# A change to a kernel

A Trainium2 kernel in Tile for eight cores. Each change is traced through the code before it is run; then its result is given, and at the end why.

## The inputs

From the reference program:

~~~python
kernel_name = 'mk_conv_preact_d2_conv_nhwc768_28efdd'
~~~

The reference program's inputs, by name, type and shape, before any split over the cores:

~~~text
x: bfloat16 [4, 32, 32, 768]
L0_conv_Wqkv: bfloat16 [768, 2304]
L0_conv_Wproj: bfloat16 [768, 768]
L0_conv_bproj: bfloat16 [768]
L0_conv_rel_pos_h: bfloat16 [63, 64]
L0_conv_rel_pos_w: bfloat16 [63, 64]
L1_conv_qkv_w: bfloat16 [768, 2304]
L1_conv_qkv_b: bfloat16 [2304]
L1_conv_proj_w: bfloat16 [768, 768]
L1_conv_proj_b: bfloat16 [768]
L1_conv_rel_pos_h: bfloat16 [95, 64]
L1_conv_rel_pos_w: bfloat16 [95, 64]
~~~

## The kernel

This version passes the check below.

~~~python
import concourse.bass as bass
import concourse.tile as tile
from concourse import mybir
BF = mybir.dt.bfloat16
HF = mybir.dt.float16
F32 = mybir.dt.float32
AF = mybir.ActivationFunctionType
OP = mybir.AluOpType
AX = mybir.AxisListType
GROUPS = [list(range(8))]
NSYNC = mybir.DependencyInfo(mybir.DependencyClass.NoSync, mybir.DependencyReason.DATA)
XW = 768 + 4
def input_shard_spec():
    return {}
def kernel(tc, ins, outs):
    nc = tc.nc
    x = ins["x"].rearrange("b h w c -> b (h w) c")
    out = outs[0].rearrange("b h w c -> b (h w) c")
    V, S, G, T, SP = nc.vector, nc.scalar, nc.gpsimd, nc.tensor, nc.sync
    pid = SP.partition_id()
    hsel = pid // 4
    gsel = pid % 4
    from contextlib import ExitStack
    es = ExitStack()
    with es:
        P = lambda name, bufs=1: es.enter_context(tc.sbuf_pool(name=name, bufs=bufs))
        cst = P("cst")
        xin = P("xin", 4)
        xtp = P("xtp", 2)
        big = P("big", 2)
        one = P("one", 1)
        pp = P("pp", 6)
        sm = P("sm", 4)
        ps_s = es.enter_context(tc.psum_pool(name="ps_s", bufs=2))
        ps_o = es.enter_context(tc.psum_pool(name="ps_o", bufs=2))
        ps_m = es.enter_context(tc.psum_pool(name="ps_m", bufs=2))
        ident = cst.tile([128, 128], BF, name="ident")
        G.memset(ident[:], 0.0)
        G.affine_select(out=ident[:], in_=ident[:], compare_op=OP.not_equal, fill=1.0,
                        base=0, pattern=[[-1, 128]], channel_multiplier=1)
        identh = cst.tile([128, 128], HF, name="identh")
        V.tensor_copy(identh[:], ident[:])
        anti = cst.tile([128, 32], BF, name="anti")
        G.memset(anti[:], 0.0)
        for b in range(4):
            sl = anti[32 * b:32 * b + 32, :]
            G.affine_select(out=sl, in_=sl, compare_op=OP.not_equal, fill=1.0,
                            base=-31, pattern=[[1, 32]], channel_multiplier=1)
        gm = cst.tile([128, 128], F32, name="gm")
        G.memset(gm[:], 0.25)
        gmv = gm[:].rearrange("p (g r) -> p g r", r=4)
        G.affine_select(out=gmv, in_=gmv, compare_op=OP.is_ge, fill=0.0, base=0,
                        pattern=[[-4, 32], [0, 4]], channel_multiplier=1)
        G.affine_select(out=gmv, in_=gmv, compare_op=OP.is_ge, fill=0.0, base=3,
                        pattern=[[4, 32], [0, 4]], channel_multiplier=-1)
        mhalf = cst.tile([128, 1], F32, name="mhalf")
        G.memset(mhalf[:], -0.5)
        kx = [[cst.tile([128, 1024], HF, name=f"kx{b}{j}") for j in range(3)] for b in range(2)]
        vx = [cst.tile([128, 8, 3, 65], HF, name=f"vx{b}") for b in range(2)]
        def load_x(step):
            ts = []
            for t in range(4):
                tl = xin.tile([128, 2, 768], BF, name="xtok")
                SP.dma_start(out=tl[:], in_=x[bass.ds(hsel * 2 + step, 1), t * 256:(t + 1) * 256, :]
                             .rearrange("b (a p) c -> (b p) a c", p=128))
                ts.append(tl)
            return ts
        def load_w(layer, w):
            wq = cst.tile([128, 6, 576], BF, name=f"wq{layer}", tag="wq")
            wv = w.rearrange("(p j) n -> p j n", j=6)
            for d, o, n in ((0, 0, 192), (192, 768 + 128, 64), (256, 768, 128), (384, 1536, 192)):
                SP.dma_start(out=wq[:, :, d:d + n], in_=wv[:, :, bass.ds(gsel * 192 + o, n)])
            return wq
        xts = {0: load_x(0)}
        wq0 = load_w(0, ins["L0_conv_Wqkv"])
        def load_rel(layer, rh, rw):
            rt = []
            for nm, r in (("h", rh), ("w", rw)):
                st = cst.tile([63, 64], BF, name=f"rst{layer}{nm}")
                S.dma_start(out=st[:], in_=r[0:63, :])
                tr = cst.tile([128, 64], BF, name=f"rt{layer}{nm}")
                rt.append((st, tr))
            return rt
        def make_rel(rt):
            for st, tr in rt:
                pt = ps_m.tile([128, 64], BF, name="m")
                for o in (0, 64):
                    T.transpose(pt[o:o + 64, 0:63], st[:], ident[0:63, 0:63])
                V.tensor_copy(tr[:, 0:63], pt[:, 0:63])
            return [tr for _, tr in rt]
        rt0 = load_rel(0, ins["L0_conv_rel_pos_h"], ins["L0_conv_rel_pos_w"])
        rt1 = load_rel(1, ins["L1_conv_rel_pos_h"], ins["L1_conv_rel_pos_w"])
        bp0h = cst.tile([128, 6], BF, name="bp0h")
        S.dma_start(out=bp0h[:], in_=ins["L0_conv_bproj"].rearrange("(p j) -> p j", j=6))
        for b in range(2):
            for j in range(3):
                base = 64 if j != 1 else 0
                kh = kx[b][j][base:base + 32, :].rearrange("p (h w) -> p h w", h=32)
                kw = kx[b][j][base + 32:base + 64, :].rearrange("p (h w) -> p h w", h=32)
                G.tensor_copy(kh, anti[base:base + 32, :].unsqueeze(2).to_broadcast([32, 32, 32]))
                G.tensor_copy(kw, anti[base + 32:base + 64, :].unsqueeze(1).to_broadcast([32, 32, 32]))
            G.memset(vx[b][:, :, :, 64:65], 1.0)
        bb = ins["L1_conv_qkv_b"][:]
        bvh = cst.tile([128, 6], BF, name="bvh")
        pbr = cst.tile([1, 768], BF, name="pbr")
        b1h = cst.tile([128, 3], BF, name="b1h")
        b1 = cst.tile([128, 3], F32, name="b1")
        bp0 = cst.tile([128, 6], F32, name="bp0")
        ones = cst.tile([1, 128], BF, name="ones")
        bvr = cst.tile([128, 6, 128], BF, name="bvr")
        bout = cst.tile([128, 768], F32, name="bout")
        wp0 = cst.tile([128, 6, 768], BF, name="wp0", tag="wp")
        xres = [[cst.tile([128, 768], BF, name=f"xres{s}{i}") for i in range(2)] for s in range(2)]
        def load_rest():
            SP.dma_start(out=wp0[:], in_=ins["L0_conv_Wproj"].rearrange("(c p) n -> p c n", p=128))
            V.tensor_copy(bp0[:], bp0h[:])
            for s in range(2):
                for i in range(2):
                    SP.dma_start(out=xres[s][i][:], in_=x[2 * i + s].rearrange("(q s p) c -> q s p c", s=8, p=16)
                                 [:, bass.ds(pid, 1), :, :])
            col = lambda o, n: bb[bass.ds(gsel * 192 + o, n)].unsqueeze(1)
            SP.dma_start(out=b1h[:, 0:1], in_=col(0, 128))
            SP.dma_start(out=b1h[0:64, 1:2], in_=col(128, 64))
            SP.dma_start(out=b1h[64:128, 1:2], in_=col(768 + 128, 64))
            SP.dma_start(out=b1h[:, 2:3], in_=col(768, 128))
            SP.dma_start(out=bvh[:], in_=bb[1536:2304].rearrange("(c p) -> p c", p=128))
            SP.dma_start(out=pbr[:], in_=ins["L1_conv_proj_b"][:].unsqueeze(0))
            V.tensor_copy(b1[:], b1h[:])
            V.memset(ones[:], 1.0)
            V.tensor_copy(bvr[:], bvh[:].unsqueeze(2).to_broadcast([128, 6, 128]))
        def make_bout():
            for n in range(2):
                pt = ps_m.tile([128, 512], F32, name="m")
                for c in range(6):
                    T.matmul(pt[:, 0:384], bvr[:, c, :], wp1[:, c, n * 384:n * 384 + 384],
                             start=(c == 0), stop=False)
                T.matmul(pt[:, 0:384], ones[:], pbr[:, n * 384:n * 384 + 384], start=False, stop=True)
                V.tensor_copy(bout[:, n * 384:n * 384 + 384], pt[:, 0:384])
        def gn_coeffs(me):
            pt = ps_m.tile([128, 2], F32, name="m")
            T.matmul(pt[:], gm[:], me, start=True, stop=True)
            g = sm.tile([128, 2], F32, name="gg")
            V.tensor_copy(g[:], pt[:])
            var = sm.tile([128, 1], F32, name="gvar")
            V.scalar_tensor_tensor(var[:], g[:, 0:1], g[:, 0:1], g[:, 1:2], OP.mult, OP.subtract)
            V.tensor_scalar(var[:], var[:], -1.0, 1e-5, OP.mult, OP.add)
            rs = sm.tile([128, 2], F32, name="grs")
            G.tensor_tensor(rs[:, 0:1], var[:], mhalf[:], OP.pow)
            V.tensor_scalar(rs[:, 1:2], g[:, 0:1], rs[:, 0:1], -1.0, OP.mult, OP.mult)
            return rs
        def to_e2(ag):
            V.scalar_tensor_tensor(ag[:, 1:2], ag[:, 0:1], ag[:, 0:1], ag[:, 1:2], OP.mult, OP.add)
        def prep0(step, res):
            xT = one.tile([128, 6, 1024], BF, name="xT", tag="shr")
            st = sm.tile([128, 16, 6], F32, name="bnst")
            for t in range(8):
                pt = ps_m.tile([128, 6, 128], BF, name="m")
                tv = xts[step][t // 2][:, t % 2, :].rearrange("q (p j) -> q p j", j=6)
                for j in range(6):
                    T.transpose(pt[:, j, :], tv[:, :, j], ident[:])
                ts = slice(t * 128, t * 128 + 128)
                S.copy(xT[:, :, ts], pt[:])
                for hh in range(2):
                    V.bn_stats(st[:, 2 * t + hh, :], xT[:, 3 * hh:3 * hh + 3, ts])
                yield 700
            ag = sm.tile([128, 2], F32, name="bnag")
            V.bn_aggr(ag[:], st[:].rearrange("p a b -> p (a b)"))
            to_e2(ag)
            rs = gn_coeffs(ag[:])
            xn = xtp.tile([128, 6, 1024], HF, name="xn")
            for j in range(6):
                V.tensor_scalar(xn[:, j, :], xT[:, j, :], rs[:, 0:1], rs[:, 1:2], OP.mult, OP.add)
            res["xn"] = xn
            yield 0
        def prep1(xr, res):
            me8 = xr[:, :, 768:XW].bitcast(F32)
            me = sm.tile([128, 2], F32, name="me")
            V.tensor_reduce(me[:], me8.rearrange("p r k -> p k r"), axis=AX.X, op=OP.add)
            rs = gn_coeffs(me[:])
            xn = xtp.tile([128, 6, 1024], HF, name="xn")
            for j in range(6):
                V.tensor_scalar(xn[:, j, :].rearrange("p (q r s) -> p q r s", q=8, r=8),
                                xr[:, :, j * 128:(j + 1) * 128].rearrange("p r (q s) -> p q r s", q=8),
                                rs[:, 0:1], rs[:, 1:2], OP.mult, OP.add)
            res["xn"] = xn
            yield 0
        def qkv(slot, wq, bias, rel, res, both=False):
            xn = res["xn"]
            q = big.tile([128, 3, 1024], HF, name="qx")
            k0, k1, k2 = kx[slot]
            turn = [0]
            def copy(on_act, dst, src, bcol=None, sc=None):
                if on_act:
                    if bcol is None:
                        S.activation(dst, src, AF.Copy, scale=1.0 if sc is None else sc)
                    else:
                        S.activation(dst, src, AF.Identity, bias=bcol, scale=1.0 if sc is None else sc)
                elif bcol is None:
                    if sc is None:
                        V.tensor_copy(dst, src)
                    else:
                        V.tensor_scalar(dst, src, sc, None, OP.mult)
                elif sc is None:
                    V.tensor_scalar(dst, src, bcol, None, OP.add)
                else:
                    V.tensor_scalar(dst, src, bcol, sc, OP.add, OP.mult)
            def act_turn():
                turn[0] += 1
                return both and turn[0] % 2 == 1
            def proj(c0, hf, evs):
                pt = ps_m.tile([128, 512], F32, name="m")
                for j in range(6):
                    T.matmul(pt[:], wq[:, j, c0:c0 + 128], xn[:, j, hf * 512:hf * 512 + 512],
                             start=(j == 0), stop=(j == 5))
                oa = act_turn() and bias is None
                for dst, p0, p1, col, sc in evs:
                    copy(oa, dst, pt[p0:p1, :], None if bias is None else bias[p0:p1, col:col + 1], sc)
                return 1600
            def vtile(t):
                pt = ps_m.tile([128, 192], F32, name="m")
                for j in range(6):
                    T.matmul(pt[:], xn[:, j, t * 128:(t + 1) * 128], wq[:, j, 384:576], start=(j == 0), stop=(j == 5))
                copy(act_turn(), vx[slot][:, t, :, 0:64], pt[:].rearrange("p (h d) -> p h d", h=3))
                return 620
            hsl = lambda hf: slice(hf * 512, hf * 512 + 512)
            for hf in range(2):
                hs = hsl(hf)
                yield proj(0, hf, [(q[0:64, 0, hs], 0, 64, 0, None), (q[64:128, 2, hs], 64, 128, 0, None)])
            for hf in range(2):
                hs = hsl(hf)
                yield proj(128, hf, [(q[0:64, 1, hs], 0, 64, 1, None), (k2[0:64, hs], 64, 128, 1, 0.125)])
            rh, rw = rel
            def rel_e(b):
                pe = ps_m.tile([128, 2, 256], F32, name="m")
                for i in range(8):
                    a = 8 * b + i
                    T.matmul(pe[64:96, :, i * 32:i * 32 + 32], rh[0:64, a:a + 32],
                             q[0:64, 0:2, a * 32:a * 32 + 32], start=True, stop=True, skip_group_check=True)
                    T.matmul(pe[96:128, :, i * 32:i * 32 + 32], rw[0:64, a:a + 32],
                             q[0:64, 0:2, a::32], start=True, stop=True, skip_group_check=True)
                oa = act_turn()
                copy(oa, q[64:96, 0:2, b * 256:b * 256 + 256], pe[64:96, :, :])
                for e in range(2):
                    copy(oa, q[96:128, e, :].rearrange("p (h w) -> p w h", w=32)[:, 8 * b:8 * b + 8, :],
                         pe[96:128, e, :].rearrange("p (w h) -> p w h", w=8))
                return 900
            def rel_o(c):
                po = ps_m.tile([128, 512], F32, name="m")
                for i in range(16):
                    a = 16 * c + i
                    T.matmul(po[0:32, i * 32:i * 32 + 32], rh[64:128, a:a + 32],
                             q[64:128, 2, a * 32:a * 32 + 32], start=True, stop=True, skip_group_check=True)
                    T.matmul(po[32:64, i * 32:i * 32 + 32], rw[64:128, a:a + 32],
                             q[64:128, 2, a::32], start=True, stop=True, skip_group_check=True)
                oa = act_turn()
                copy(oa, q[0:32, 2, c * 512:c * 512 + 512], po[0:32, :])
                copy(oa, q[32:64, 2, :].rearrange("p (h w) -> p w h", w=32)[:, 16 * c:16 * c + 16, :],
                     po[32:64, :].rearrange("p (w h) -> p w h", h=32))
                return 900
            yield rel_e(0)
            yield proj(256, 0, [(k0[0:64, hsl(0)], 0, 64, 2, 0.125), (k1[64:128, hsl(0)], 64, 128, 2, 0.125)])
            yield rel_e(1)
            yield proj(256, 1, [(k0[0:64, hsl(1)], 0, 64, 2, 0.125), (k1[64:128, hsl(1)], 64, 128, 2, 0.125)])
            yield rel_e(2)
            yield vtile(0)
            yield vtile(1)
            yield rel_e(3)
            yield vtile(2)
            yield vtile(3)
            yield rel_o(0)
            yield vtile(4)
            yield vtile(5)
            yield rel_o(1)
            yield vtile(6)
            yield vtile(7)
            res["q"] = q
        def attention(slot, q, fill=None, hook=None):
            on = big.tile([128, 8, 192], HF, name="on")
            units = [(hf, head, kp) for hf in range(2) for head in range(3) for kp in range(4)]
            sps = {}
            def scores(n):
                hf, head, kp = units[n]
                qi = (0, 2, 1)[head]
                sp = ps_s.tile([128, 2, 512], F32, name="s")
                for u in range(2):
                    kt = 2 * kp + u
                    T.matmul(sp[:, u, :], kx[slot][head][:, kt * 128:kt * 128 + 128],
                             q[:, qi, hf * 512:hf * 512 + 512], start=True, stop=True)
                sps[n] = sp
            st = dict(until=0, quota=0.0, owed=0.0)
            def filler(n):
                if fill is None or n < st["until"]:
                    return
                st["owed"] += st["quota"]
                while st["owed"] >= 0:
                    c = next(fill, None)
                    if c is None:
                        return
                    if isinstance(c, tuple):
                        st["until"], st["quota"] = c
                        if n < st["until"]:
                            st["owed"] = 0.0
                            return
                    else:
                        st["owed"] -= c
            scores(0)
            scores(1)
            po = first = None
            for n, (hf, head, kp) in enumerate(units):
                if kp == 0:
                    po = ps_o.tile([128, 4, 65], F32, name="o")
                pr = pp.tile([128, 2, 512], BF, name="pr")
                S.activation(pr[:], sps.pop(n)[:], AF.Exp)
                if n + 2 < 24:
                    scores(n + 2)
                filler(n)
                for u in range(2):
                    kt = 2 * kp + u
                    for qs in range(4):
                        m = T.matmul(po[:, qs, :], pr[:, u, qs * 128:qs * 128 + 128],
                                     vx[slot][:, kt, head, :],
                                     start=(kt == 0 and qs == 0), stop=(kt == 7), skip_group_check=True)
                        if kt == 0:
                            if qs == 0:
                                first = m
                            else:
                                tc.add_manual_dep(m.ins, first.ins.name, NSYNC, reason="bank clear first")
                if kp == 3:
                    rc = sm.tile([128, 4, 1], F32, name="rc")
                    V.reciprocal(rc[:], po[:, :, 64:65])
                    V.tensor_tensor(on[:, 4 * hf:4 * hf + 4, head * 64:head * 64 + 64], po[:, :, 0:64],
                                    rc[:].to_broadcast([128, 4, 64]), OP.mult)
                    if head == 2 and hook is not None:
                        hook(on, hf)
            for c in (fill or ()):
                pass
            return on
        def a2a(src, dst, pattern):
            with tc.collective(replica_groups=GROUPS, shared_outs=[dst], sems=1) as cc:
                inc = cc.remote_dma_broadcast_einops(dst, src, remote_sem=cc.sems[0], rearrange=pattern)
                cc.wait_inc(cc.sems[0], inc, acquire=[dst])
        x1own = [cst.tile([128, 6, 2, 2, 64], HF, name=f"x1own{s}") for s in range(2)]
        def send0(on):
            onr = big.tile([128, 8, 192], HF, name="onr")
            a2a(on[:], onr[:], "R (S p) q f -> S (q p) R f")
            return onr
        def finish0(step, onr, res):
            oT = big.tile([128, 6, 2, 128], HF, name="oT")
            for i in range(2):
                src = onr[:, 4 * i:4 * i + 4, :].rearrange("p r f -> p (r f)")
                pt = ps_m.tile([128, 6, 128], HF, name="m")
                for c in range(6):
                    T.transpose(pt[:, c, :], src[:, c * 128:c * 128 + 128], identh[:])
                V.tensor_copy(oT[:, :, i, :], pt[:])
                yield 500
            wpv = wp0[:].rearrange("p c (q j) -> p c q j", j=6)
            for j in range(6):
                pt = ps_m.tile([128, 2, 128], F32, name="m")
                for c in range(6):
                    T.matmul(pt[:], wpv[:, c, :, j], oT[:, c, :, :], start=(c == 0), stop=(c == 5),
                             skip_group_check=True)
                    if c == 0:
                        for i in range(2):
                            T.matmul(pt[:, i, :], xres[step][i][:].rearrange("q (p j) -> q p j", j=6)[:, :, j],
                                     ident[:], start=False, stop=False, skip_group_check=True)
                V.tensor_scalar(x1own[step][:, j].rearrange("p h i t -> p i h t"),
                                pt[:].rearrange("p i (h t) -> p i h t", h=2), bp0[:, j:j + 1], None, OP.add)
                yield 950
            xsi = one.tile([128, 8, XW], mybir.dt.uint16, name="xs", tag="xs")
            xs = xsi[:].bitcast(HF)
            for i in range(2):
                src = x1own[step][:, :, :, i, :].rearrange("p j h t -> p (j h) t")
                V.tensor_copy(xs[:, 4 * i:4 * i + 4, 0:768].rearrange("p r (a t) -> p r a t", t=64),
                              src.unsqueeze(1).to_broadcast([128, 4, 12, 64]))
                st = sm.tile([128, 2, 6], F32, name="bnst1")
                for hh in range(2):
                    V.bn_stats(st[:, hh, :], src[:, 6 * hh:6 * hh + 6, :])
                ag = sm.tile([128, 2], F32, name="bnag")
                V.bn_aggr(ag[:], st[:].rearrange("p a b -> p (a b)"))
                to_e2(ag)
                V.tensor_scalar(xs[:, 4 * i:4 * i + 4, 768:XW].bitcast(F32),
                                ag[:].unsqueeze(1).to_broadcast([128, 4, 2]), 0.125, None, OP.mult)
            xri = big.tile([128, 8, XW], mybir.dt.uint16, name="xr")
            a2a(xsi[:], xri[:], "R p S f -> S p R f")
            res["xr"] = xri[:].bitcast(HF)
            yield 0
        def send1(on, hf):
            onr = big.tile([64, 8, 192], HF, name="onr1")
            a2a(on[:, 4 * hf:4 * hf + 4, :], onr[:], "R (S p) q f -> S (q p) R f")
            return onr
        def finish1(step, hf, onr):
            oT = big.tile([128, 6, 128], HF, name="oT1")
            pt = ps_m.tile([128, 6, 128], HF, name="m")
            for i in range(2):
                src = onr[:, 4 * i:4 * i + 4, :].rearrange("p r f -> p (r f)")
                for c in range(6):
                    T.transpose(pt[:, c, 64 * i:64 * i + 64], src[:, c * 128:c * 128 + 128], identh[0:64, 0:64])
            V.tensor_copy(oT[:], pt[:])
            yield 900
            y = big.tile([128, 768], BF, name="y")
            for n in range(2):
                pt = ps_m.tile([128, 384], F32, name="m")
                pv = pt[:].rearrange("q (p j) -> q p j", j=6)
                for c in range(6):
                    T.matmul(pt[:], oT[:, c, :], wp1[:, c, n * 384:n * 384 + 384], start=(c == 0),
                             stop=(c == 5), skip_group_check=True)
                    if c == 0:
                        for j in range(6):
                            T.matmul(pv[:, :, j], x1own[step][:, j, hf, :, :].rearrange("p i t -> p (i t)"),
                                     identh[:, 64 * n:64 * n + 64], start=False, stop=False, skip_group_check=True)
                V.tensor_tensor(y[:, n * 384:n * 384 + 384], pt[:], bout[:, n * 384:n * 384 + 384], OP.add)
                yield 1600
            yr = one.tile([128, 8, 768], BF, name="yr", tag=("shr", "xs")[hf])
            with tc.collective(replica_groups=GROUPS, shared_outs=[yr[:]], sems=1) as cc:
                inc = cc.remote_dma_broadcast_einops(yr[:], y[:], remote_sem=cc.sems[0], repeat="R p c -> S p R c")
                cc.wait_inc(cc.sems[0], inc, acquire=[yr[:]])
            for i in range(2):
                dst = out[2 * i + step].rearrange("(q s p) c -> q p s c", s=8, p=16)
                for q in range(4):
                    SP.dma_start(out=dst[4 * hf + q], in_=yr[64 * i + 16 * q:64 * i + 16 * q + 16, :, :])
            yield 0
        def run(g):
            for _ in g:
                pass
        r0, r1, r2, r3 = {}, {}, {}, {}
        got = {}
        def first():
            yield from prep0(0, r0)
            r0["rel0"] = make_rel(rt0)
            yield from qkv(0, wq0, None, r0["rel0"], r0, True)
        def slot0():
            xts[1] = load_x(1)
            load_rest()
            r0["rel1"] = make_rel(rt1)
            yield (0, 1100)
            yield from prep0(1, r1)
            yield from qkv(1, wq0, None, r0["rel0"], r1)
        def slot12(step, onr, res):
            yield (4, 1400)
            yield from finish0(step, onr, res)
            yield (17, 2200)
            yield from prep1(res["xr"], res)
            yield from qkv(step, wq1, b1, r0["rel1"], res)
        def slot3():
            yield (1, 900)
            make_bout()
            yield 2000
            yield from finish1(0, 0, got[2, 0])
            yield from finish1(0, 1, got[2, 1])
            yield (16, 900)
            yield from finish1(1, 0, got[3, 0])
        run(first())
        on0 = attention(0, r0["q"], slot0())
        onr0 = send0(on0)
        wq1 = load_w(1, ins["L1_conv_qkv_w"])
        on1 = attention(1, r1["q"], slot12(0, onr0, r2))
        onr1 = send0(on1)
        wp1 = cst.tile([128, 6, 768], BF, name="wp1", tag="wp")
        SP.dma_start(out=wp1[:], in_=ins["L1_conv_proj_w"].rearrange("(c p) n -> p c n", p=128))
        def hook(step):
            def f(on, hf):
                got[step, hf] = send1(on, hf)
            return f
        attention(0, r2["q"], slot12(1, onr1, r3), hook(2))
        attention(1, r3["q"], slot3(), hook(3))
        run(finish1(1, 1, got[3, 1]))
~~~

## The check

Each version is built for the chip and then run in the instruction-level simulator with its race detector on. The run must end, and the outputs must be finite and agree with the reference within bounds. A version can fail by a data race, a semaphore race, a deadlock, NaN or inf, wrong values, a read of memory that it has not written, or a refusal by the build. The simulator fills memory that was never written with NaN and refuses most reads of bytes that still belong to an earlier tile. Tile gives a tile its slot at its first write; tiles of one tag take their slots in the order in which the code first writes them, while other ready work may be reordered; a deadlock over slots is found when the kernel is built. The race detector takes semaphore waits and drains, with what follows from them, as order. Queue order serves between TensorE's matmuls and transposes, except in the row-tile case below; on another engine it does not order a compute instruction's write after an earlier compute instruction's read, whatever the distance. It also counts as data races, when nothing orders them, two engines on one PSUM bank and 32-partition quadrant, reads included; two matmuls from different row tiles of one tiling mode into one bank and quadrant; and two Pool instructions in which different Q7 cores both read or both write the same 16 partitions, the cores being counted from each operand's start partition. A wait on an engine's compute instruction covers its earlier compute instructions. Most reads of SBUF or PSUM bytes last written under another tensor's name are refused, padding included.

## Change 1, to the kernel above

~~~diff
--- before.py
+++ after.py
@@ -56,7 +56,7 @@
         mhalf = cst.tile([128, 1], F32, name="mhalf")
         G.memset(mhalf[:], -0.5)
         kx = [[cst.tile([128, 1024], HF, name=f"kx{b}{j}") for j in range(3)] for b in range(2)]
-        vx = [cst.tile([128, 8, 3, 65], HF, name=f"vx{b}") for b in range(2)]
+        vx = [[cst.tile([128, 8, 65], HF, name=f"vx{b}{j}") for j in range(3)] for b in range(2)]
         def load_x(step):
             ts = []
             for t in range(4):
@@ -66,13 +66,19 @@
                 ts.append(tl)
             return ts
         def load_w(layer, w):
-            wq = cst.tile([128, 6, 576], BF, name=f"wq{layer}", tag="wq")
-            wv = w.rearrange("(p j) n -> p j n", j=6)
-            for d, o, n in ((0, 0, 192), (192, 768 + 128, 64), (256, 768, 128), (384, 1536, 192)):
-                SP.dma_start(out=wq[:, :, d:d + n], in_=wv[:, :, bass.ds(gsel * 192 + o, n)])
-            return wq
+            raw = one.tile([128, 6, 576], BF, name="wraw", tag="xs")
+            wqk = cst.tile([128, 6, 3, 2, 64], BF, name=f"wqk{layer}")
+            wv = cst.tile([128, 6, 192], BF, name=f"wv{layer}")
+            src = w.rearrange("(p j) n -> p j n", j=6)
+            for i in range(2):
+                SP.dma_start(out=raw[:, :, i * 192:i * 192 + 192], in_=src[:, :, bass.ds(gsel * 192 + 768 * i, 192)])
+            SP.dma_start(out=wv[:], in_=src[:, :, bass.ds(gsel * 192 + 1536, 192)])
+            for h in range(3):
+                for i in range(2):
+                    G.tensor_copy(wqk[:, :, h, i, :], raw[:, :, i * 192 + h * 64:i * 192 + h * 64 + 64])
+            return wqk, wv
         xts = {0: load_x(0)}
-        wq0 = load_w(0, ins["L0_conv_Wqkv"])
+        wts0 = load_w(0, ins["L0_conv_Wqkv"])
         def load_rel(layer, rh, rw):
             rt = []
             for nm, r in (("h", rh), ("w", rw)):
@@ -99,7 +105,7 @@
                 kw = kx[b][j][base + 32:base + 64, :].rearrange("p (h w) -> p h w", h=32)
                 G.tensor_copy(kh, anti[base:base + 32, :].unsqueeze(2).to_broadcast([32, 32, 32]))
                 G.tensor_copy(kw, anti[base + 32:base + 64, :].unsqueeze(1).to_broadcast([32, 32, 32]))
-            G.memset(vx[b][:, :, :, 64:65], 1.0)
+                G.memset(vx[b][j][:, :, 64:65], 1.0)
         bb = ins["L1_conv_qkv_b"][:]
         bvh = cst.tile([128, 6], BF, name="bvh")
         pbr = cst.tile([1, 768], BF, name="pbr")
@@ -118,11 +124,9 @@
                 for i in range(2):
                     SP.dma_start(out=xres[s][i][:], in_=x[2 * i + s].rearrange("(q s p) c -> q s p c", s=8, p=16)
                                  [:, bass.ds(pid, 1), :, :])
-            col = lambda o, n: bb[bass.ds(gsel * 192 + o, n)].unsqueeze(1)
-            SP.dma_start(out=b1h[:, 0:1], in_=col(0, 128))
-            SP.dma_start(out=b1h[0:64, 1:2], in_=col(128, 64))
-            SP.dma_start(out=b1h[64:128, 1:2], in_=col(768 + 128, 64))
-            SP.dma_start(out=b1h[:, 2:3], in_=col(768, 128))
+            for i in range(2):
+                SP.dma_start(out=b1h[64 * i:64 * i + 64, :],
+                             in_=bb[bass.ds(gsel * 192 + 768 * i, 192)].rearrange("(h d) -> d h", h=3))
             SP.dma_start(out=bvh[:], in_=bb[1536:2304].rearrange("(c p) -> p c", p=128))
             SP.dma_start(out=pbr[:], in_=ins["L1_conv_proj_b"][:].unsqueeze(0))
             V.tensor_copy(b1[:], b1h[:])
@@ -184,112 +188,84 @@
                                 rs[:, 0:1], rs[:, 1:2], OP.mult, OP.add)
             res["xn"] = xn
             yield 0
-        def qkv(slot, wq, bias, rel, res, both=False):
+        def qkv(slot, h, wts, bias, rel, res, both=False):
+            wqk, wv = wts
             xn = res["xn"]
-            q = big.tile([128, 3, 1024], HF, name="qx")
-            k0, k1, k2 = kx[slot]
-            turn = [0]
-            def copy(on_act, dst, src, bcol=None, sc=None):
-                if on_act:
-                    if bcol is None:
-                        S.activation(dst, src, AF.Copy, scale=1.0 if sc is None else sc)
-                    else:
-                        S.activation(dst, src, AF.Identity, bias=bcol, scale=1.0 if sc is None else sc)
-                elif bcol is None:
-                    if sc is None:
-                        V.tensor_copy(dst, src)
-                    else:
-                        V.tensor_scalar(dst, src, sc, None, OP.mult)
-                elif sc is None:
-                    V.tensor_scalar(dst, src, bcol, None, OP.add)
-                else:
-                    V.tensor_scalar(dst, src, bcol, sc, OP.add, OP.mult)
-            def act_turn():
-                turn[0] += 1
-                return both and turn[0] % 2 == 1
-            def proj(c0, hf, evs):
+            q = big.tile([128, 1024], HF, name=f"qx{h}")
+            k, v = kx[slot][h], vx[slot][h]
+            base = 64 if h == 1 else 0
+            rb = 64 - base
+            rh, rw = rel
+            def qk(hf):
+                hs = slice(hf * 512, hf * 512 + 512)
                 pt = ps_m.tile([128, 512], F32, name="m")
                 for j in range(6):
-                    T.matmul(pt[:], wq[:, j, c0:c0 + 128], xn[:, j, hf * 512:hf * 512 + 512],
+                    T.matmul(pt[:], wqk[:, j, h, :, :].rearrange("p a d -> p (a d)"), xn[:, j, hs],
                              start=(j == 0), stop=(j == 5))
-                oa = act_turn() and bias is None
-                for dst, p0, p1, col, sc in evs:
-                    copy(oa, dst, pt[p0:p1, :], None if bias is None else bias[p0:p1, col:col + 1], sc)
-                return 1600
-            def vtile(t):
-                pt = ps_m.tile([128, 192], F32, name="m")
+                dq, dk = q[base:base + 64, hs], k[base:base + 64, hs]
+                if both and hf == 0:
+                    S.copy(dq, pt[0:64, :])
+                    S.activation(dk, pt[64:128, :], AF.Copy, scale=0.125)
+                elif bias is None:
+                    V.tensor_copy(dq, pt[0:64, :])
+                    V.tensor_scalar(dk, pt[64:128, :], 0.125, None, OP.mult)
+                else:
+                    V.tensor_scalar(dq, pt[0:64, :], bias[0:64, h:h + 1], None, OP.add)
+                    V.tensor_scalar(dk, pt[64:128, :], bias[64:128, h:h + 1], 0.125, OP.add, OP.mult)
+            def rel_rows(c):
+                pe = ps_m.tile([128, 512], F32, name="m")
+                bs = slice(base, base + 64)
+                for i in range(32):
+                    if i < 16:
+                        a = 16 * c + i
+                        T.matmul(pe[rb:rb + 32, i * 32:i * 32 + 32], rh[bs, a:a + 32],
+                                 q[bs, a * 32:a * 32 + 32], start=True, stop=True, skip_group_check=True)
+                    T.matmul(pe[rb + 32:rb + 64, i::32], rw[bs, i:i + 32],
+                             q[bs, 512 * c + i:512 * c + 512:32], start=True, stop=True, skip_group_check=True)
+                S.copy(q[rb:rb + 64, c * 512:c * 512 + 512], pe[rb:rb + 64, :])
+            yield 0
+            for hf in range(2):
+                qk(hf)
+                yield 1600
+            pv = ps_m.tile([128, 8, 64], F32, name="m")
+            first = None
+            for t in range(8):
                 for j in range(6):
-                    T.matmul(pt[:], xn[:, j, t * 128:(t + 1) * 128], wq[:, j, 384:576], start=(j == 0), stop=(j == 5))
-                copy(act_turn(), vx[slot][:, t, :, 0:64], pt[:].rearrange("p (h d) -> p h d", h=3))
-                return 620
-            hsl = lambda hf: slice(hf * 512, hf * 512 + 512)
-            for hf in range(2):
-                hs = hsl(hf)
-                yield proj(0, hf, [(q[0:64, 0, hs], 0, 64, 0, None), (q[64:128, 2, hs], 64, 128, 0, None)])
-            for hf in range(2):
-                hs = hsl(hf)
-                yield proj(128, hf, [(q[0:64, 1, hs], 0, 64, 1, None), (k2[0:64, hs], 64, 128, 1, 0.125)])
-            rh, rw = rel
-            def rel_e(b):
-                pe = ps_m.tile([128, 2, 256], F32, name="m")
-                for i in range(8):
-                    a = 8 * b + i
-                    T.matmul(pe[64:96, :, i * 32:i * 32 + 32], rh[0:64, a:a + 32],
-                             q[0:64, 0:2, a * 32:a * 32 + 32], start=True, stop=True, skip_group_check=True)
-                    T.matmul(pe[96:128, :, i * 32:i * 32 + 32], rw[0:64, a:a + 32],
-                             q[0:64, 0:2, a::32], start=True, stop=True, skip_group_check=True)
-                oa = act_turn()
-                copy(oa, q[64:96, 0:2, b * 256:b * 256 + 256], pe[64:96, :, :])
-                for e in range(2):
-                    copy(oa, q[96:128, e, :].rearrange("p (h w) -> p w h", w=32)[:, 8 * b:8 * b + 8, :],
-                         pe[96:128, e, :].rearrange("p (w h) -> p w h", w=8))
-                return 900
-            def rel_o(c):
-                po = ps_m.tile([128, 512], F32, name="m")
-                for i in range(16):
-                    a = 16 * c + i
-                    T.matmul(po[0:32, i * 32:i * 32 + 32], rh[64:128, a:a + 32],
-                             q[64:128, 2, a * 32:a * 32 + 32], start=True, stop=True, skip_group_check=True)
-                    T.matmul(po[32:64, i * 32:i * 32 + 32], rw[64:128, a:a + 32],
-                             q[64:128, 2, a::32], start=True, stop=True, skip_group_check=True)
-                oa = act_turn()
-                copy(oa, q[0:32, 2, c * 512:c * 512 + 512], po[0:32, :])
-                copy(oa, q[32:64, 2, :].rearrange("p (h w) -> p w h", w=32)[:, 16 * c:16 * c + 16, :],
-                     po[32:64, :].rearrange("p (w h) -> p w h", h=32))
-                return 900
-            yield rel_e(0)
-            yield proj(256, 0, [(k0[0:64, hsl(0)], 0, 64, 2, 0.125), (k1[64:128, hsl(0)], 64, 128, 2, 0.125)])
-            yield rel_e(1)
-            yield proj(256, 1, [(k0[0:64, hsl(1)], 0, 64, 2, 0.125), (k1[64:128, hsl(1)], 64, 128, 2, 0.125)])
-            yield rel_e(2)
-            yield vtile(0)
-            yield vtile(1)
-            yield rel_e(3)
-            yield vtile(2)
-            yield vtile(3)
-            yield rel_o(0)
-            yield vtile(4)
-            yield vtile(5)
-            yield rel_o(1)
-            yield vtile(6)
-            yield vtile(7)
-            res["q"] = q
-        def attention(slot, q, fill=None, hook=None):
-            on = big.tile([128, 8, 192], HF, name="on")
-            units = [(hf, head, kp) for hf in range(2) for head in range(3) for kp in range(4)]
+                    m = T.matmul(pv[:, t, :], xn[:, j, t * 128:t * 128 + 128], wv[:, j, h * 64:h * 64 + 64],
+                                 start=(t == 0 and j == 0), stop=(j == 5), skip_group_check=True)
+                    if t == 0 and j == 0:
+                        first = m
+                    elif j == 0:
+                        tc.add_manual_dep(m.ins, first.ins.name, NSYNC, reason="bank clear first")
+                if t == 3:
+                    yield 850
+            S.copy(v[:, :, 0:64], pv[:])
+            yield 850
+            for c in range(2):
+                rel_rows(c)
+                if c == 1:
+                    res[h] = q
+                yield 700
+        ORDER = [(0, 0), (1, 0), (0, 1), (1, 1), (0, 2), (1, 2)]
+        ORDER_LAST = [(0, 0), (1, 0), (0, 1), (0, 2), (1, 1), (1, 2)]
+        def attention(slot, res, fill, order, hook=None):
+            on = [big.tile([128, 4, 192], HF, name=f"on{hf}") for hf in range(2)] if hook else \
+                big.tile([128, 8, 192], HF, name="on")
+            units = [(hf, head, kp) for hf, head in order for kp in range(4)]
             sps = {}
+            st = dict(until=0, quota=0.0, owed=0.0)
             def scores(n):
                 hf, head, kp = units[n]
-                qi = (0, 2, 1)[head]
+                while head not in res:
+                    next(fill)
                 sp = ps_s.tile([128, 2, 512], F32, name="s")
                 for u in range(2):
                     kt = 2 * kp + u
                     T.matmul(sp[:, u, :], kx[slot][head][:, kt * 128:kt * 128 + 128],
-                             q[:, qi, hf * 512:hf * 512 + 512], start=True, stop=True)
+                             res[head][:, hf * 512:hf * 512 + 512], start=True, stop=True)
                 sps[n] = sp
-            st = dict(until=0, quota=0.0, owed=0.0)
             def filler(n):
-                if fill is None or n < st["until"]:
+                if n < st["until"]:
                     return
                 st["owed"] += st["quota"]
                 while st["owed"] >= 0:
@@ -306,6 +282,7 @@
             scores(0)
             scores(1)
             po = first = None
+            left = {0: 3, 1: 3}
             for n, (hf, head, kp) in enumerate(units):
                 if kp == 0:
                     po = ps_o.tile([128, 4, 65], F32, name="o")
@@ -317,8 +294,7 @@
                 for u in range(2):
                     kt = 2 * kp + u
                     for qs in range(4):
-                        m = T.matmul(po[:, qs, :], pr[:, u, qs * 128:qs * 128 + 128],
-                                     vx[slot][:, kt, head, :],
+                        m = T.matmul(po[:, qs, :], pr[:, u, qs * 128:qs * 128 + 128], vx[slot][head][:, kt, :],
                                      start=(kt == 0 and qs == 0), stop=(kt == 7), skip_group_check=True)
                         if kt == 0:
                             if qs == 0:
@@ -328,11 +304,13 @@
                 if kp == 3:
                     rc = sm.tile([128, 4, 1], F32, name="rc")
                     V.reciprocal(rc[:], po[:, :, 64:65])
-                    V.tensor_tensor(on[:, 4 * hf:4 * hf + 4, head * 64:head * 64 + 64], po[:, :, 0:64],
-                                    rc[:].to_broadcast([128, 4, 64]), OP.mult)
-                    if head == 2 and hook is not None:
-                        hook(on, hf)
-            for c in (fill or ()):
+                    dst = on[hf][:, :, head * 64:head * 64 + 64] if hook else \
+                        on[:, 4 * hf:4 * hf + 4, head * 64:head * 64 + 64]
+                    V.tensor_tensor(dst, po[:, :, 0:64], rc[:].to_broadcast([128, 4, 64]), OP.mult)
+                    left[hf] -= 1
+                    if left[hf] == 0 and hook:
+                        hook(on[hf], hf)
+            for c in fill:
                 pass
             return on
         def a2a(src, dst, pattern):
@@ -386,7 +364,7 @@
             yield 0
         def send1(on, hf):
             onr = big.tile([64, 8, 192], HF, name="onr1")
-            a2a(on[:, 4 * hf:4 * hf + 4, :], onr[:], "R (S p) q f -> S (q p) R f")
+            a2a(on[:], onr[:], "R (S p) q f -> S (q p) R f")
             return onr
         def finish1(step, hf, onr):
             oT = big.tile([128, 6, 128], HF, name="oT1")
@@ -424,43 +402,61 @@
                 pass
         r0, r1, r2, r3 = {}, {}, {}, {}
         got = {}
-        def first():
+        def start():
             yield from prep0(0, r0)
             r0["rel0"] = make_rel(rt0)
-            yield from qkv(0, wq0, None, r0["rel0"], r0, True)
+            yield from qkv(0, 0, wts0, None, r0["rel0"], r0, True)
         def slot0():
             xts[1] = load_x(1)
             load_rest()
             r0["rel1"] = make_rel(rt1)
-            yield (0, 1100)
+            yield (0, 1000)
+            yield from qkv(0, 1, wts0, None, r0["rel0"], r0)
             yield from prep0(1, r1)
-            yield from qkv(1, wq0, None, r0["rel0"], r1)
-        def slot12(step, onr, res):
-            yield (4, 1400)
-            yield from finish0(step, onr, res)
-            yield (17, 2200)
-            yield from prep1(res["xr"], res)
-            yield from qkv(step, wq1, b1, r0["rel1"], res)
+            yield from qkv(0, 2, wts0, None, r0["rel0"], r0)
+            yield from qkv(1, 0, wts0, None, r0["rel0"], r1)
+        def slot1():
+            yield (0, 2000)
+            yield from qkv(1, 1, wts0, None, r0["rel0"], r1)
+            yield from finish0(0, onr0, r2)
+            yield (7, 900)
+            yield from qkv(1, 2, wts0, None, r0["rel0"], r1)
+            yield (14, 1100)
+            yield from prep1(r2["xr"], r2)
+            yield (17, 1100)
+            yield from qkv(0, 0, wts1, b1, r0["rel1"], r2)
+        def slot2():
+            yield (0, 2000)
+            yield from qkv(0, 1, wts1, b1, r0["rel1"], r2)
+            yield from finish0(1, onr1, r3)
+            yield (7, 900)
+            yield from qkv(0, 2, wts1, b1, r0["rel1"], r2)
+            yield (14, 1100)
+            yield from prep1(r3["xr"], r3)
+            yield (17, 1100)
+            yield from qkv(1, 0, wts1, b1, r0["rel1"], r3)
         def slot3():
-            yield (1, 900)
+            yield (0, 1400)
+            yield from qkv(1, 1, wts1, b1, r0["rel1"], r3)
             make_bout()
             yield 2000
+            yield from qkv(1, 2, wts1, b1, r0["rel1"], r3)
             yield from finish1(0, 0, got[2, 0])
             yield from finish1(0, 1, got[2, 1])
-            yield (16, 900)
+            yield (19, 1100)
             yield from finish1(1, 0, got[3, 0])
-        run(first())
-        on0 = attention(0, r0["q"], slot0())
-        onr0 = send0(on0)
-        wq1 = load_w(1, ins["L1_conv_qkv_w"])
-        on1 = attention(1, r1["q"], slot12(0, onr0, r2))
-        onr1 = send0(on1)
-        wp1 = cst.tile([128, 6, 768], BF, name="wp1", tag="wp")
-        SP.dma_start(out=wp1[:], in_=ins["L1_conv_proj_w"].rearrange("(c p) n -> p c n", p=128))
         def hook(step):
             def f(on, hf):
                 got[step, hf] = send1(on, hf)
             return f
-        attention(0, r2["q"], slot12(1, onr1, r3), hook(2))
-        attention(1, r3["q"], slot3(), hook(3))
+        run(start())
+        wts1 = load_w(1, ins["L1_conv_qkv_w"])
+        on0 = attention(0, r0, slot0(), ORDER)
+        onr0 = send0(on0)
+        on1 = attention(1, r1, slot1(), ORDER)
+        onr1 = send0(on1)
+        wp1 = cst.tile([128, 6, 768], BF, name="wp1", tag="wp")
+        attention(0, r2, slot2(), ORDER, hook(2))
+        SP.dma_start(out=wp1[:], in_=ins["L1_conv_proj_w"].rearrange("(c p) n -> p c n", p=128))
+        attention(1, r3, slot3(), ORDER_LAST, hook(3))
         run(finish1(1, 1, got[3, 1]))
~~~

### Trace

1. The diff, hunk by hunk.
 - `vx`: two tiles [128,8,3,65] become six [128,8,65].
 - `load_w`: staging `raw` in pool `one` under tag "xs", plus `wqk{layer}` and `wv{layer}` without a shared tag; twelve G copies over the two layers.
 - The ones-memset moves into the j loop.
 - `b1h` is loaded by two DMAs.
 - `qkv` works on one head, with `qx{h}`, `pv` in one PSUM bank and a new `rel_rows`.
 - `attention` takes an `order` and calls `next(fill)` in `scores`; `on0`/`on1` are used where a hook exists.
 - `send1` takes a whole tile.
 - The slot generators are reordered, layer 1 weights load earlier, and the `wp1` DMA moves after the third attention.

2. Weights. `raw[:, :, i * 192:i * 192 + 192]` receives columns gsel*192+768*i: q for i=0, k for i=1. The G copies read columns i*192+h*64. For h=2, i=1 that is 320..383, inside the 384 written; columns 384..575 are never read. `wqk[:, j, h, :, :]` flattens to 128 contiguous columns, so the product has q in PSUM rows 0-63 and k in 64-127. Every Pool copy starts at partition 0 on both sides, so each Q7 core keeps its own 16 partitions. The "xs" order is wraw, wraw, xs, xs, yr, yr: each earlier user finishes without needing a later one.

3. Bias. `rearrange("(h d) -> d h", h=3)` puts q bias of head h in b1[0:64,h] and k bias in b1[64:128,h]. The evacuation uses `bias[0:64, h:h + 1]` with pt[0:64] and `bias[64:128, h:h + 1]` with pt[64:128]. For k, `OP.add, OP.mult` with 0.125 gives (k+b)/8, as before. The V bias still goes through `make_bout`.

4. Do q rows meet the right k rows? The one-hot rows sit at 64..127 for j=0,2 and 0..63 for j=1. New `base` is 0 for h=0,2 and 64 for h=1, with rb the other half. K is written at base and relative terms at rb. They match.

5. `rel_rows`. c=0, i=0: rh[:,0:32] by q tokens 0..31 into columns 0..31; rw[:,0:32] by tokens 0,32,..,480 into columns 0,32,..,480. Middle, c=0, i=20: only the rw matmul runs, 16 columns from 20. c=1, i=31: tokens 543,575,..,1023, which is 16, into columns 31,63,..,511. Column h*32+w is thus the right token, and the 512 columns of both quadrants are filled before `S.copy`. Each tile uses one row tile only, rows base..base+63, for every matmul, so no two row tiles write one quadrant there. Every matmul has start=True and none accumulates, so clearing neighbours' bits loses nothing.

6. `pv` holds 8*64 fp32, exactly 2 KiB. Only t=0, j=0 has start=True. The Trainium skill's PSUM page says first_mm clears bits over the whole bank in the quadrants written, and a later matmul without it overwrites where the bit is clear. Could a t>0 group be moved before the clear? `tc.add_manual_dep(m.ins, first.ins.name, NSYNC, ...)` covers each j=0, and j>0 follows its j=0 over the same bytes. TensorE queue order suffices. The yield at t=3 leaves the bank open, but scores and outputs use other pools.

7. Does `next(fill)` break control? In slot 0, head 1 first appears at unit 8, asked at n=6. By n=5 the quota is 6000 against 6300 for qkv(0,1), so at most a last piece is forced. `res[h] = q` precedes the last yield, so the loop stops on a number before any tuple. In slot 1, head 2 is asked at n=14; any forcing again stops inside qkv(1,2), before `(14, 1100)`. A lost tuple would change only timing anyway, except in slot 3.

8. Slot 3: could `got[3, 0]` be read before it exists? ORDER_LAST ends hf 0 at n=15, where the hook sets it. `yield (19, 1100)` is taken by `filler`, and forcing ends at r3[2], earlier. Closed. The third `onr1` needs got[2,0] released: 6300+2000+6300=14600 plus 4100 puts both finish1 transposes before about 18700, which 1400 per unit reaches by n=13. No cycle shows.

9. Rotations. `xn`: third allocation in slot 1, after qkv(0,2) of r0 in slot 0; fourth in slot 2, after qkv(1,2) of r1. `qx0`: third write in slot 1, after attention 0. kx[0]/vx[0] are rewritten only after attention 0's reads. r2's heads 1 and 2 are made in slot 2 before their first scores. `wp1` is first written after finish0(1), the last reader of wp0; make_bout comes later.

10. PSUM: 4 banks for s, 2 for o, 2 for m, eight as before.

11. SBUF, bytes per partition, 32-byte padded, after the change.
 - cst: ident, identh, anti, gm, mhalf 1120; kx 12288; vx 6*1056=6336; wqk and wv 2*(4608+2304)=13824; rel tiles 1024; bp0h, bvh, b1h, b1, bp0 160; pbr 1536; ones 256; bvr 1536; bout 3072; wp 9216; xres 6144; x1own 6144. Sum 62656.
 - xin 12288, xtp 24576, pp 12288, sm 2560, one 12288+12352=24640.
 - big: qx 6144, on 3072, on0+on1 3072, onr 3072, oT 3072, xr 12352, onr1 3072, oT1 1536, y 1536 = 36928, twice 73856.
 - Total 62656+12288+24576+12288+2560+24640+73856=212864.

 The skill's SBUF page gives 224 KiB less 16 KiB of descriptor scratch, 212992. It fits with 128 bytes left. Whether the builder keeps constants of its own is not printed.

12. Engine legality. `S.copy(v[:, :, 0:64], pv[:])` reads fp32 PSUM and writes SBUF; no Pool operand is in PSUM. `on[:]` of [128,4,192] matches the einops pattern: 4*16=64 rows. Both hook tiles have all three heads written before the hook, since `left[hf]` counts three.

13. Weighing. No ordering or value fault was found. The riskiest new access is the shared-bank V accumulation, closed by the `add_manual_dep` line; the greatest remaining doubt is the 128-byte SBUF margin. The forecast is a pass, with a refusal for space as the main alternative.

Verdict before the run: it passes the check (chance of passing: 70 in 100).

### Result

The version was refused by the build.

~~~text
ValueError: Not enough space for pool "sm" with 2.5 kb per partition, max_allocated=0 in MemoryType.SB. There was 2.46875 kb per partition left
Pool allocated at kernel.py:33
~~~

## Trying a fix

Step 11 counted 212864 bytes and step 13 doubted its margin of 128. The message gives `sm` a need of 2.5 KiB, or 2560 bytes, and leaves it 2.46875 KiB, or 2528. The earlier SBUF pools of step 11 sum to 210304, so the builder had 212832 to give, 160 below the assumed 212992, and the request is 32 bytes too large. The change set this off with the untagged `wqk`/`wv` tiles and the separate `on0`/`on1` tiles. A repair has to free 32 bytes without touching those. In `sm`, `me` and `bnag` are both short-lived [128, 2] F32 tiles, each with four padded slots of 32 bytes. One tag for both returns 128 bytes and shortens no large rotation.

~~~diff
--- before.py
+++ after.py
@@ -179,5 +179,5 @@
         def prep1(xr, res):
             me8 = xr[:, :, 768:XW].bitcast(F32)
-            me = sm.tile([128, 2], F32, name="me")
+            me = sm.tile([128, 2], F32, name="me", tag="bnag")
             V.tensor_reduce(me[:], me8.rearrange("p r k -> p k r"), axis=AX.X, op=OP.add)
             rs = gn_coeffs(me[:])
~~~

Pool `sm` falls from 2560 to 2432 bytes against 2528 available, leaving 96. The shared tag is first written by two `prep0` runs, then twice per `finish0` and once per `prep1`; every earlier holder is read before a later one needs its slot, so no slot cycle arises, and each tile is written whole. The remaining risk is a fault in the new schedule, collectives or strided `rel_rows` output that the space refusal hid, though the walk through them shows none. Chance of passing: 80 in 100.

The patched version passed the check.

The run confirms that 32 missing bytes were the only refusal and that nothing hidden behind it fails the check; the patched version was not run on a chip. The patch cures the fault and keeps the whole change. It gives up separate rotations: `me` and `bnag` now share four slots. The cause names two sources of the growth, but the six `vx` tiles also add 64 bytes, more than the shortfall.

## Why change 1 failed

Every SBUF pool is open at once, so their padded sums must fit together; by Tile's description, tiles of one tag share `bufs` slots sized to the largest. Before the change one tag held `wq` for both layers and `on` alone served all four attentions. The kernel then needed 199744 bytes, `sm` included, and the change added 13120. Nothing printed explains the builder's missing 160 bytes.

On a chip. The build refuses this version, so no program exists and nothing reaches a chip.

The trace in hindsight. Step 11 went wrong at "It fits with 128 bytes left." Its sums are right, but it took the skill's approximate usable size (about 208 KiB) as the builder's exact limit. It noted that constants of the builder's own are not printed, yet still wrote "fits". After 13120 bytes of growth, so thin a margin deserved to make a refusal for space an even or likelier outcome, not the lesser alternative of step 13. The exact gap of 160 bytes follows only from the message. Apart from space, the patched version's pass bears out the forecast that no order or value fault would fail the check.

Two smaller counts were also off. In step 7 the first `filler` call adds a quota of 0 before it fetches `(0, 1000)`, so the quota by n=5 is 5000, not 6000; one piece is still forced. In step 8, 1400 times 13 is 18200, below 18700, so the printed sum does not give n=13. The two pieces of 700 that `next(fill)` forces at n=10 are never charged to `owed`, which lowers the need to 17300, so n=13 is right after all. That is before the hook at n=15, so the finding stands.

To carry over. When a change splits a shared tag, adds tiles under new names or enlarges a tag's largest tile, total every SBUF pool open at once in padded bytes, each tag's largest tile times the tag's `bufs` (here always its pool's); a margin of a hundred-odd bytes under 224 KiB less 16 KiB does not show a fit, since here the builder had 160 bytes less.
